# A change to a kernel

A Trainium2 kernel in raw Bass. Each change is traced through the code before it is run; then its result is given, and at the end why.

## The inputs

The reference program's inputs, by name, type and shape:

~~~text
x: float32 [4, 1024, 256]
cond_1024: float32 [4, 256]
ctx_1024: float32 [4, 77, 256]
L0_xcond_w_ada: float32 [256, 2304]
L0_xcond_b_ada: float32 [2304]
L0_xcond_w_qkv: float32 [256, 768]
L0_xcond_b_qkv: float32 [768]
L0_xcond_w_so: float32 [256, 256]
L0_xcond_b_so: float32 [256]
L0_xcond_w_q: float32 [256, 256]
L0_xcond_b_q: float32 [256]
L0_xcond_w_kv: float32 [256, 512]
L0_xcond_b_kv: float32 [512]
L0_xcond_w_co: float32 [256, 256]
L0_xcond_b_co: float32 [256]
L0_xcond_w_m1: float32 [256, 2048]
L0_xcond_b_m1: float32 [2048]
L0_xcond_w_m2: float32 [1024, 256]
L0_xcond_b_m2: float32 [256]
L1_xcond_ln_gamma: float32 [256]
L1_xcond_ln_beta: float32 [256]
L1_xcond_Wq: float32 [256, 256]
L1_xcond_Wk: float32 [256, 256]
L1_xcond_Wv: float32 [256, 256]
L1_xcond_router_W: float32 [768, 3]
L1_xcond_router_b: float32 [3]
L1_xcond_e_w1: float32 [3, 768, 512]
L1_xcond_e_b1: float32 [3, 512]
L1_xcond_e_w2: float32 [3, 512, 256]
L1_xcond_e_b2: float32 [3, 256]
L1_xcond_gate_w1: float32 [768, 256]
L1_xcond_gate_b1: float32 [256]
L1_xcond_gate_w2: float32 [256, 256]
L1_xcond_gate_b2: float32 [256]
L1_xcond_out_w: float32 [256, 256]
L1_xcond_out_b: float32 [256]
~~~

## The kernel

This version passes the check below. Parts that the changes do not touch are left out, as marked.

~~~python
from contextlib import ExitStack
import concourse.bass as bass
from concourse import mybir
F32 = mybir.dt.float32
BF16 = mybir.dt.bfloat16
ALU = mybir.AluOpType
ACT = mybir.ActivationFunctionType
AX = mybir.AxisListType
P = 128
NB, L, C = 4, 1024, 256
CB = C // P
WIN, SHIFT = 128, 64
TILES = 2
UT = TILES * WIN
UNITS = L // UT
H, D = 16, 16
SLOTS, PAIR, PAR = 4, 2, 2
# ... lines 18 to 22 left out
E = 3
RH = 2 * C
RB = RH // P
W1N = E * RH + C
W1B = W1N // P
EPS0, EPS1 = 1e-6, 1e-5
# ... lines 29 to 43 left out
       for bank, jobs in enumerate(BANK_JOBS) for i, name in enumerate(jobs)}
COLS = {}
# ... lines 46 to 54 left out
BIAS = ["so", "co", "mo", "e0", "e1", "e2", "g2"]
# ... lines 56 to 60 left out
def bass_pixart_experts(nc, x, cond, ctx_in, w_ada, b_ada, w_qkv, b_qkv, w_so, b_so, w_q, b_q, w_kv, b_kv,
# ... lines 62 to 66 left out
    with ExitStack() as stack:
# ... lines 68 to 85 left out
        MT = sb("MT", [P, CB, C])
# ... lines 87 to 91 left out
        mods = sb("mods", [P, NB, 12])
# ... lines 93 to 103 left out
        modS = sb("modS", [P, 4])
# ... lines 105 to 116 left out
        xin = sb("xin", [P, TILES, C])
        x1 = sb("x1", [P, TILES, C])
        x2 = sb("x2", [P, TILES, C])
        xnA = sb("xnA", [P, TILES, C])
        xnB = sb("xnB", [P, TILES, C])
# ... lines 122 to 134 left out
        S = prob_or_scores[:, :].rearrange("p (t h c) -> p t h c", t=TILES, h=H)
# ... lines 136 to 141 left out
        M1 = sb("M1", [P, TILES, H, 8])
# ... lines 143 to 147 left out
        hE = gT[:, :, :].rearrange("p (a k) t -> p a k t", a=2)
# ... lines 149 to 164 left out
        ew2 = gT
# ... lines 166 to 182 left out
        stats = [sem(f"ln_stats{i}") for i in range(4)]
        rstds = [sem(f"ln_rstd{i}") for i in range(4)]
        normed = [sem(f"normed{i}") for i in range(4)]
# ... lines 186 to 193 left out
        cols_loaded, ada_loaded, rows_loaded, wa_loaded = sem("cols_loaded"), sem("ada_loaded"), sem("rows_loaded"), sem("wa_loaded")
        folded_loaded, anchor_loaded, ew2_loaded, wb_loaded = sem("folded_loaded"), sem("anchor_loaded"), sem("ew2_loaded"), sem("wb_loaded")
        consts, dve_step, init_full, init_read, init_tanh = sem("consts"), sem("dve_step"), sem("init_full"), sem("init_read"), sem("init_tanh")
        silu_ready, helpers_ready, prepared, prepared_b = sem("silu_ready"), sem("helpers_ready"), sem("prepared"), sem("prepared_b")
        fold_full, fold_read = sem("fold_full"), sem("fold_read")
        fullA, readA, doneA, gatedA = sem("prepA_full"), sem("prepA_read"), sem("prepA_done"), sem("gatedA")
        fullB, readB, doneB, gatedB = sem("prepB_full"), sem("prepB_read"), sem("prepB_done"), sem("gatedB")
        mod_ready = sem("mod_ready")
        stepA, stepB = sem("prepA_step"), sem("prepB_step")
        passed = sem("passed")
        rrow = sb("rrow", [NB, E])
# ... lines 205 to 207 left out
        def wait_drained(eng, name, u):
            bank, i, n = JOB[name]
            eng.wait_ge(drained[bank], u * n + (i + 2))
# ... lines 211 to 213 left out
        def alone(eng):
            eng.sem_inc(passed, 1)
        def bank_of(name):
            return psum[JOB[name][0]]
        HEADS = [(s, j, e) for s in range(SLOTS) for j in range(PAIR) for e in range(PAR)]
        def head(s, i):
            return 8 * (i // PAR) + 2 * s + i % PAR
        col_loads = [("ada", b_ada, 9 * CB), ("qkv", b_qkv, 3 * CB), ("q", b_q, CB), ("kv", b_kv, 2 * CB), ("m1", b_m1, 2 * HJ),
                     ("gamma", gamma, CB), ("beta", beta, CB), ("e_b1", e_b1.rearrange("e r -> (e r)"), E * RB),
                     ("gate_b1", gate_b1, CB), ("cond", cond.rearrange("b c -> (b c)"), NB * CB),
                     ("e_b2", e_b2.rearrange("e c -> (e c)"), E * CB)]
# ... lines 225 to 228 left out
        ew1 = [e_w1[e].rearrange("(k p) n -> p k n", p=P) for e in range(E)]
        gw1 = blocks(gate_w1)
        def part_loads(dst, part):
            k = slice(part * CB, (part + 1) * CB)
            return [(dst[:, :, e * RH:(e + 1) * RH], ew1[e][:, k, :]) for e in range(E)] + \
                   [(dst[:, :, E * RH:W1N], gw1[:, k, :])]
        cols_loads = [(colrows[COLS[n]:COLS[n] + k, :], v.rearrange("(k p) -> k p", p=P)) for n, v, k in col_loads]
        ada_loads = [(Wada[k], w_ada[k * P:(k + 1) * P, :]) for k in range(CB)]
        def every_batch(dst, v):
            return dst, rank1(v).to_broadcast([NB, v.shape[0]])
        rows_loads = [every_batch(ada[:, :, :].rearrange("b s c -> b (s c)"), b_ada)] + \
                     [every_batch(rows[:, i, :], v) for i, v in enumerate((b_so, b_co, b_m2))]
        wa_loads = [(Wso[:, :, :], blocks(w_so)), (Wco[:, :, :], blocks(w_co)), (Wqkv[:, :, :], blocks(w_qkv)),
                    (Wkv[:, :, :], blocks(w_kv)), (Wq2[:, :, :], blocks(w_q))]
        folded_loads = [every_batch(rrow[:, :], router_b), (out_row[:, :], rank1(out_b)), (rows[0:1, BIAS.index("g2"), :], rank1(gate_b2)),
                        (Rw[:, :, :], blocks(router_w)), (outw, blocks(out_w)), (wk_sb, blocks(wk1)), (wq_sb, blocks(wq1))]
        anchor_loads = part_loads(W1an, 2)
# ... lines 246 to 253 stand in the diff
        def _(sp):
# ... lines 255 to 261 stand in the diff
                at = ((u >> 2) & 3) * L
                uu = u & 3
                first = at + uu * UT + SHIFT
                return first, first + WIN, at + ((uu + 1) & 3) * UT
            def load_x(u):
                r0, r1, r2 = spans(u)
                sp.dma_start(xin[:, 0, :], x_rows[bass.ds(r0, WIN), :]).then_inc(x_loaded, 16)
                sp.dma_start(xin[0:SHIFT, 1, :], x_rows[bass.ds(r1, SHIFT), :]).then_inc(x_loaded, 16)
                sp.dma_start(xin[SHIFT:WIN, 1, :], x_rows[bass.ds(r2, SHIFT), :]).then_inc(x_loaded, 16)
            def store_y(u):
                r0, r1, r2 = spans(u)
                sp.wait_ge(y_ready, u + 1)
                alone(sp)
                sp.dma_start(out_rows[bass.ds(r0, WIN), :], acc[:, 0, :]).then_inc(y_stored, 16)
                sp.dma_start(out_rows[bass.ds(r1, SHIFT), :], acc[0:SHIFT, 1, :]).then_inc(y_stored, 16)
                sp.dma_start(out_rows[bass.ds(r2, SHIFT), :], acc[SHIFT:WIN, 1, :]).then_inc(y_stored, 16)
            def load_wm2():
# ... lines 279 to 301 stand in the diff
                load_ctx(b + 1)
                with sp.Fori(0, UNITS - 1) as r:
                    u = b * UNITS + r
                    wait_drained(sp, "so", u + 1)
                    alone(sp)
# ... lines 307 to 309 left out
                wait_full(sp, "mo", u)
                alone(sp)
                load_wm2()
                wait_drained(sp, "so", u + 1)
                alone(sp)
                load_x(u + 2)
                store_y(u)
            sp.wait_ge(wm2_loaded, 16 * (NB + 1))
            sp.wait_ge(y_stored, 48 * NB * UNITS + 16)
            sp.wait_ge(x_loaded, 48 * (NB * UNITS + 2))
            sp.wait_ge(ctx_loaded, 16 * (NB + 1))
        @block.tensor
        def _(pe):
            def prep_weights():
                pe.wait_ge(consts, 9)
                pe.wait_ge(cols_loaded, 16 * len(cols_loads))
                pe.transpose(psum[0][:, 0:NCOL], colrows[:, :], ident[0:NCOL, 0:NCOL]).then_inc(init_full, 1)
                pe.wait_ge(silu_ready, 1)
                pe.wait_ge(ada_loaded, 16 * CB)
# ... lines 329 to 334 left out
                pe.wait_ge(wa_loaded, 16 * len(wa_loads))
# ... lines 336 to 347 left out
            def fold_bank(name):
                n = FOLD_JOBS.index(name)
                if n == 0:
                    pe.wait_ge(init_read, 9)
                if n >= 3:
                    pe.wait_ge(fold_read, n - 2)
                return psum[5 + n % 3]
            def fold_gates(b):
                bk = fold_bank(f"G{b}")
                for g in range(2):
                    m = pe.matmul(bk[:, g * C:(g + 1) * C], onehot[:, b, :], ada[:, 3 * g + 2, :], start=True, stop=True)
                m.then_inc(fold_full, 1)
            def fold_mlp_gates(n):
                bk = fold_bank(f"M{n}")
                for i in range(2):
# ... lines 363 to 369 stand in the diff
                m.then_inc(fold_full, 1)
                bk = fold_bank("r1")
                pe.wait_ge(fold_read, FOLD_JOBS.index("r0") + 1)
                for b in range(NB):
                    m = pe.matmul(bk[:, b * E:(b + 1) * E], onehot[:, b, :], rrow[:, :], start=True, stop=True)
                m.then_inc(fold_full, 1)
            def fold_expert_biases():
                for name, es in (("b01", (0, 1)), ("b2", (2,))):
                    bk = fold_bank(name)
                    for e in es:
                        for k in range(CB):
                            col = COLS["e_b2"] + e * CB + k
                            m = pe.matmul(bk[0:1, (e % 2) * C:(e % 2 + 1) * C], cols[:, col:col + 1], outw[:, k, :],
# ... lines 383 to 388 stand in the diff
                        for h in range(CB):
                            m = pe.transpose(bk[:, h * C + k * P:h * C + (k + 1) * P], w[:, k, h * P:(h + 1) * P], ident[:, :])
                    m.then_inc(fold_full, 1)
            def fold_qk():
                bk = fold_bank("MT")
                pe.wait_ge(fold_read, FOLD_JOBS.index("wq") + 1)
                for c in range(CB):
                    for h in range(CB):
                        m = pe.matmul(bk[:, c * C:(c + 1) * C], wkT[:, h, c * P:(c + 1) * P], wqT[:, h, :], start=(h == 0), stop=(h == CB - 1))
                m.then_inc(fold_full, 1)
            def fold_anchor():
                bk = fold_bank("anchor")
                pe.wait_ge(anchor_loaded, 16 * len(anchor_loads))
                for n in range(W1B):
                    for k in range(CB):
                        m = pe.matmul(bk[:, n * NB:(n + 1) * NB], W1an[:, k, n * P:(n + 1) * P], condT[:, k, :],
                                      start=(k == 0), stop=(k == CB - 1))
                m.then_inc(fold_full, 1)
            def fold_turn_second(e):
                pe.wait_ge(ew2_loaded, 16 if e < 2 else 32)
                src = e * RB if e < 2 else 0
                for h in range(CB):
                    bk = fold_bank(f"t{e}{h}")
                    for k in range(RB):
                        m = pe.transpose(bk[:, k * P:(k + 1) * P], ew2[:, src + k, h * P:(h + 1) * P], ident[:, :])
                    m.then_inc(fold_full, 1)
            def fold_second(e):
                pe.wait_ge(fold_read, FOLD_JOBS.index(f"t{e}1") + 1)
                for k2 in range(RB // 2):
                    bk = fold_bank(f"p{e}{k2}")
                    for k in (2 * k2, 2 * k2 + 1):
                        for h in range(CB):
                            m = pe.matmul(bk[:, (k % 2) * C:(k % 2 + 1) * C], e2T[h][:, k * P:(k + 1) * P], outw[:, h, :],
                                          start=(h == 0), stop=(h == CB - 1))
                    m.then_inc(fold_full, 1)
# ... lines 424 to 440 left out
            def prep_b_context(b):
# ... lines 442 to 445 left out
                for c in range(CB):
                    for k in range(CB):
                        m = pe.matmul(psum[3][:, C + c * LC:C + (c + 1) * LC], MT[:, k, c * P:(c + 1) * P], ctxT[:, k, :],
                                      start=(k == 0), stop=(k == CB - 1))
                m.then_inc(fullB, 1)
            def prep_b_evidence(b, n):
                if n == 0:
                    pe.wait_ge(readB, b * 5 + 1)
# ... lines 454 to 462 left out
            def turn(name, src, u, sem_, per):
                wait_free(pe, name, u)
                bk = bank_of(name)
                for t in range(TILES):
                    pe.wait_ge(sem_, u * per + (t + 1))
                    for f in range(CB):
                        m = pe.transpose(bk[:, f * UT + t * P:f * UT + (t + 1) * P], src[:, t, f * P:(f + 1) * P], ident[:, :])
                m.then_inc(full[JOB[name][0]], 1)
# ... lines 471 to 492 left out
            def a_k(u):
                wait_drained(pe, "ln1", u)
# ... lines 495 to 515 left out
            def a_turn_probs(t, s, u):
                pe.wait_ge(probs, u * (TILES * SLOTS) + (t * SLOTS + s + 1))
# ... lines 518 to 521 left out
            def a_values(t, s, u):
                if s == 0:
                    wait_free(pe, f"pv{t}", u)
                wait_drained(pe, f"p{t}{s}", u)
                for i in range(HPS):
                    h = head(s, i)
                    m = pe.matmul(psum[4][:, h * DV:(h + 1) * DV], probT[:, s, i, :], va[:, t, h, :], start=True, stop=True)
                if s == SLOTS - 1:
                    m.then_inc(full[4], 1)
# ... lines 531 to 548 left out
            def a_cross_scores(t, s, u):
                if t == 0 and s == 0:
                    wait_drained(pe, "q2", u)
                wait_free(pe, f"c{t}{s}", u)
                r = slice(32 * s, 32 * s + 32)
                for j in range(PAIR):
                    m = pe.matmul(psum[s][:, j * PAR * LC:(j + 1) * PAR * LC].rearrange("p (e k) -> p e k", e=PAR),
                                  q2T[r, j, t * P:(t + 1) * P], kc[r, :, j, :], start=True, stop=True)
                m.then_inc(full[s], 1)
            def a_turn_picked(t, s, u):
                if s % 2 == 0:
                    pe.wait_ge(picked, u * (TILES * 2) + (2 * t + s // 2 + 1))
                wait_free(pe, f"y{t}{s}", u)
                for i in range(HPS):
                    m = pe.transpose(psum[s][0:LC, i * P:(i + 1) * P], Dx[:, t, s * HPS + i, :], ident[:, :])
                m.then_inc(full[s], 1)
            def a_cross_values(t, s, u):
                if s == 0:
                    wait_free(pe, f"xv{t}", u)
                wait_drained(pe, f"y{t}{s}", u)
                for i in range(HPS):
                    h = head(s, i)
                    m = pe.matmul(psum[4][:, h * DV:(h + 1) * DV], probT[0:LC, s, i, :], vc[:, h, :], start=True, stop=True)
                if s == SLOTS - 1:
                    m.then_inc(full[4], 1)
            def b_hidden(j, u):
                name = f"m{j}"
                if j == 0:
                    wait_drained(pe, "ln3", u)
# ... lines 578 to 594 left out
            def b_turn_normed(u):
                turn("ln4", xnB, u, normed[3], TILES)
            def b_proto_scores(u):
                wait_drained(pe, "ln4", u)
                wait_free(pe, "ps", u)
                for t in range(TILES):
                    for k in range(CB):
                        m = pe.matmul(psum[7][:, t * (LC + E):(t + 1) * (LC + E)], nxT[:, k, t * P:(t + 1) * P], GpR[:, k, :],
# ... lines 603 to 610 left out
            def b_router(u):
                wait_free(pe, "rt", u)
                for t in range(TILES):
                    m = pe.matmul(psum[7][:, t * E:(t + 1) * E], wT[:, t * P:(t + 1) * P], Vp[:, W1N:W1N + E], start=True, stop=True)
# ... lines 615 to 631 left out
            def b_second(e, blocks_, u):
                name = f"e{e}"
                for k in blocks_:
# ... lines 635 to 639 left out
                    for t in range(TILES):
                        m = pe.matmul(psum[7][:, t * C:(t + 1) * C], hE[:, e % 2, k, t * P:(t + 1) * P], W2p[:, e * RB + k, :],
                                      start=False, stop=(k == RB - 1), skip_group_check=True)
                    if k == RB - 1:
# ... lines 644 to 649 left out
            def first_unit(u):
# ... lines 651 to 656 left out
                a_v(0, u)
                a_v(1, u)
                context_values(0)
# ... lines 660 to 708 stand in the diff
                pe.wait_ge(wb_loaded, 16 * (len(wb_loads) + len(evidence_loads)))
                pe.wait_ge(prepared_b, 1)
            def both(ua, ub, first=None, last=None):
                a_k(ua)
                if first is not None:
                    for name in ("hg", "h21", "g2"):
                        wait_drained(pe, name, ub - 1)
                    alone(pe)
                    prep_b_context(first)
                if last is not None:
                    context_turned(last)
                a_q(ua)
                if first is not None:
                    prep_b_evidence(first, 0)
                    prep_b_evidence(first, 1)
                a_v(0, ua)
                if last is not None:
                    context_keys(last)
                if first is not None:
                    prep_b_evidence(first, 2)
# ... lines 729 to 744 stand in the diff
                b_hidden(1, ub)
                a_turn_probs(0, 2, ua)
                a_turn_probs(0, 3, ua)
# ... lines 748 to 750 left out
                if first is not None:
                    pe.wait_ge(gatedB, first * HJ + HJ)
# ... lines 753 to 757 left out
                a_values(0, 0, ua)
                a_values(0, 1, ua)
                b_hidden(4, ub)
                a_values(0, 2, ua)
                a_values(0, 3, ua)
# ... lines 763 to 768 left out
                a_values(1, 0, ua)
                a_values(1, 1, ua)
                b_down(4, ub)
                a_values(1, 2, ua)
                a_values(1, 3, ua)
                b_hidden(5, ub)
                a_turn_outputs("o1", on, "pv1", ua)
                if last is not None:
# ... lines 777 to 785 left out
                for s in range(SLOTS):
                    a_cross_scores(0, s, ua)
                a_cross_scores(1, 0, ua)
                a_cross_scores(1, 1, ua)
                b_turn_normed(ub)
                a_cross_scores(1, 2, ua)
                a_cross_scores(1, 3, ua)
                b_proto_scores(ub)
                b_first_nx("h00", 0, ub)
# ... lines 795 to 797 left out
                b_first_evidence("h00", 0, ub)
# ... lines 799 to 804 left out
                for s in range(SLOTS):
                    a_turn_picked(0, s, ua)
                b_first("h20", 2 * RH, ub)
                a_cross_values(0, 0, ua)
                a_cross_values(0, 1, ua)
# ... lines 810 to 836 left out
        def _(act):
            def copy_job(dst, name, u, view=None):
                wait_full(act, name, u)
                act.activation(dst, bank_of(name)[:, :] if view is None else view, ACT.Copy).then_inc(drained[JOB[name][0]], 1)
# ... lines 841 to 852 left out
            def a_modulate(name, mod, u):
                if name == "ln1":
                    act.wait_ge(mod_ready, u + 1)
# ... lines 856 to 867 left out
            def a_exp(t, s, u):
                wait_drained(act, f"s{t}{s}", u)
                act.activation(prob[:, s], prob[:, s], ACT.Exp, scale=float(D) ** -0.5).then_inc(probs, 1)
# ... lines 871 to 881 left out
            def a_cross_exp(t, half, u):
                act.wait_ge(shifted, u * (TILES * SLOTS) + (2 * (2 * t + half) + 2))
# ... lines 884 to 893 left out
            def b_tanh_first(name, dst, d0, n0, u):
                i = FIRST_ORDER.index(name)
# ... lines 896 to 901 left out
                for n in range(2):
                    o = dst[:, d0 + n, :]
# ... lines 904 to 908 left out
            def b_modulate(u):
                modulate(hB, "ln3", u, lambda f: modB[:, f:f + 1], lambda f: modB[:, CB + f:CB + f + 1])
# ... lines 911 to 925 left out
            def stage_a(u):
                a_modulate("ln1", modS, u)
                a_keys(u)
                a_copy_values(u)
                for s in range(SLOTS):
                    a_exp(0, s, u)
                for s in range(SLOTS):
                    a_copy_turned(0, s, u, "p")
                for s in range(SLOTS):
                    a_exp(1, s, u)
                for s in range(SLOTS):
# ... lines 937 to 940 left out
                for t in range(TILES):
                    for s in range(SLOTS):
                        a_copy_scores(t, s, u)
                for t in range(TILES):
                    a_cross_exp(t, 0, u)
                    a_cross_exp(t, 1, u)
                    for s in range(SLOTS):
                        a_copy_turned(t, s, u, "y", LC)
                a_copy_outputs("o2", oT2, u)
# ... lines 950 to 959 stand in the diff
                b_tanh_mlp(0, ub)
                a_exp(0, 3, ua)
                a_copy_values(ua)
# ... lines 963 to 967 left out
                for s in range(SLOTS):
                    a_exp(1, s, ua)
# ... lines 970 to 979 left out
                if last is not None:
# ... lines 981 to 983 left out
                for s in range(SLOTS):
# ... lines 985 to 992 left out
                b_tanh_first("h00", hE[:, 0], 0, 0, ub)
                b_route_exp(ub)
                b_tanh_first("h01", hE[:, 0], 2, 2, ub)
                a_cross_exp(0, 0, ua)
                b_tanh_first("h10", hE[:, 1], 0, 4, ub)
                a_cross_exp(0, 1, ua)
                b_tanh_first("h11", hE[:, 1], 2, 6, ub)
                for s in range(SLOTS):
                    a_copy_turned(0, s, ua, "y", LC)
                b_tanh_first("h20", hE[:, 0], 0, 8, ub)
                a_cross_exp(1, 0, ua)
                a_cross_exp(1, 1, ua)
                b_tanh_first("h21", hE[:, 0], 2, 10, ub)
                for s in range(SLOTS):
# ... lines 1007 to 1016 left out
            with act.Fori(0, NB) as b:
                both(b * UNITS + 1, b * UNITS, first=b)
# ... lines 1019 to 1023 left out
        def _(pool):
            def rstd_of(i, eps, u):
                pool.wait_ge(stats[i], u * 4 + 4)
                alone(pool)
                pool.tensor_scalar(vare[i][:, :], mv[i][:, :, 1], eps, None, ALU.add).then_inc(rstds[i], 1)
                pool.wait_ge(rstds[i], u * 2 + 1)
                pool.tensor_tensor(rstd[i][:, :], vare[i][:, :], neghalf[:, :], ALU.pow).then_inc(rstds[i], 1)
            def a_shift(t, s, u):
                pool.wait_ge(topk, u * TOPK_PER_UNIT + (topk_base(t, s) + HPS))
                g = slice(s * HPS, (s + 1) * HPS)
                pool.tensor_tensor(Dx[:, t, g, :], S[:, t, g, :], M1[:, t, g, 0:1].to_broadcast([P, HPS, LC]), ALU.subtract)\
                    .then_inc(shifted, 1)
            def gate_a(b):
                for n, (dst, w) in enumerate(((Wso_g, Wso), (Wco_g, Wco))):
                    for k in range(CB):
                        pool.tensor_tensor(dst[:, k, :], w[:, k, :], Gall[:, bass.ds((b & 3) * 3 + n, 1), :]
# ... lines 1040 to 1045 left out
            def cross(u):
                for t in range(TILES):
                    for s in range(SLOTS):
                        a_shift(t, s, u)
# ... lines 1050 to 1056 stand in the diff
                rstd_of(2, EPS0, ub)
                if first is not None:
                    gate_b(first)
                if last is not None:
                    wait_full(pool, "co", ub)
                    alone(pool)
                    gate_a(last)
                rstd_of(1, EPS0, ua)
                rstd_of(3, EPS1, ub)
# ... lines 1066 to 1071 left out
            pool.memset(va[:, :, :, :], 1.0).then_inc(consts, 1)
            pool.memset(vc[:, :, :], 1.0).then_inc(consts, 1)
            pool.memset(bias3[:, :, :], 0.0).then_inc(consts, 1)
            pool.wait_ge(consts, 8)
# ... lines 1076 to 1081 stand in the diff
            pool.wait_ge(prepared_b, 1)
            with pool.Fori(0, NB) as b:
                both(b * UNITS + 1, b * UNITS, first=b)
                with pool.Fori(1, UNITS - 1) as r:
# ... lines 1086 to 1089 left out
        def _(dve):
# ... lines 1091 to 1100 left out
            def three_parts(np_, r0, r1):
                n = r1 - r0
                cur = rows[0:np_, r0:r1, :]
                part, rest = split_b[0:np_, 0:n, :], split[0:np_, 0:n, :]
                for p in range(3):
                    chain(dve.tensor_copy(part, cur))
                    chain(dve.tensor_copy(bias3[32 * p:32 * p + np_, r0:r1, :], part))
                    if p < 2:
                        chain(dve.tensor_tensor(rest, cur, part, ALU.subtract))
                        cur = rest
            def prep_weights():
# ... lines 1112 to 1125 left out
                dve.tensor_scalar(siluT[:, :, :], siluT[:, :, :], 0.5, None, ALU.mult).then_inc(silu_ready, 1)
                for n, col in enumerate((COLS["qkv"] + 2 * CB, COLS["kv"] + CB)):
                    chain(dve.tensor_copy(bv4[:, n], cols[:, col:col + CB].rearrange("p (k a) -> p k a", a=1).to_broadcast([P, CB, NB])))
                chain(dve.tensor_scalar(b1half[:, :], cols[:, COLS["m1"]:COLS["m1"] + HJ], 0.5, None, ALU.mult))
# ... lines 1130 to 1135 stand in the diff
                    v = ada[:, s0:s1, :].rearrange("b s c -> b (s c)")
                    read_job(1 + n, lambda: dve.tensor_tensor(v, psum[1 + n][0:NB, 0:(s1 - s0) * C], v, ALU.add))
                so_co = rows[:, 0:2, :].rearrange("b n c -> b (n c)")
                read_job(6, lambda: dve.tensor_tensor(so_co, psum[6][0:NB, :], so_co, ALU.add))
                def read_mods():
                    v = psum[7][:, 0:12 * NB].rearrange("p (n b) -> p b n", b=NB)
                    for n, one in enumerate((1.0, 0.0, 1.0, 0.0, 1.0, 0.0)):
                        i = dve.tensor_scalar(mods[:, :, n * CB:(n + 1) * CB], v[:, :, n * CB:(n + 1) * CB], one, None, ALU.add)
# ... lines 1144 to 1150 left out
            def prep_bias_rows():
                three_parts(NB, 0, 3)
                dve.tensor_copy(M2[0:1, 2, 0:1], rows[0:1, 0, 0:1]).then_inc(prepared, 1)
            def read_fold(name, *ops):
                n = FOLD_JOBS.index(name)
# ... lines 1156 to 1158 left out
                ops[-1](psum[5 + n % 3]).then_inc(fold_read, 1)
            def fold_gates(b):
                read_fold(f"G{b}", lambda bk: dve.tensor_copy(Gall[:, b * 3:b * 3 + 2, :].rearrange("p g c -> p (g c)"), bk[:, :]))
            def fold_mlp_gates(n):
                read_fold(f"M{n}", *[lambda bk, i=i: dve.tensor_scalar(Gall[:, (2 * n + i) * 3 + 2, :], bk[:, i * C:(i + 1) * C], 0.5, None, ALU.mult)
                                     for i in range(2)])
            def fold_router():
                dve.wait_ge(folded_loaded, 16 * len(folded_loads))
                dve.tensor_copy(GpR[:, :, LC:LC + E], Rw[:, 0:CB, :])
                read_fold("r0", lambda bk: dve.tensor_tensor(rrow[:, :], bk[0:NB, 0:E], rrow[:, :], ALU.add))
                read_fold("r1", lambda bk: dve.tensor_copy(rbias_all[:, :, :].rearrange("p b e -> p (b e)"), bk[:, 0:NB * E]))
            def fold_expert_biases():
                dve.wait_ge(folded_loaded, 16 * len(folded_loads))
                e0 = BIAS.index("e0")
                read_fold("b01", *[lambda bk, e=e: dve.tensor_tensor(rows[0:1, e0 + e, :], bk[0:1, e * C:(e + 1) * C], out_row[:, :], ALU.add)
                                   for e in range(2)])
                read_fold("b2", lambda bk: dve.tensor_tensor(rows[0:1, e0 + 2, :], bk[0:1, 0:C], out_row[:, :], ALU.add))
                dve.wait_ge(fold_read, FOLD_JOBS.index("b2") + 1)
                chain(dve.tensor_scalar(rows[0:1, e0:e0 + E, :], rows[0:1, e0:e0 + E, :], 0.5, None, ALU.mult))
            def fold_turn_qk():
                for name, w in (("wk", wkT), ("wq", wqT)):
                    read_fold(name, lambda bk: dve.tensor_copy(w[:, :, :].rearrange("p h c -> p (h c)"), bk[:, :]))
            def fold_qk():
                read_fold("MT", lambda bk: dve.tensor_copy(MT[:, :, :].rearrange("p h c -> p (h c)"), bk[:, :]))
            def fold_anchor():
                def read(bk):
                    v = bk[:, 0:W1B * NB].rearrange("p (n b) -> p b n", b=NB)
                    b1 = cols[:, COLS["e_b1"]:COLS["e_b1"] + W1B]
                    for b in range(NB):
                        i = dve.tensor_tensor(betas[:, b, :], v[:, b, :], b1, ALU.add)
                    return i
                read_fold("anchor", read)
            def fold_turn_second(e):
                for h in range(CB):
                    read_fold(f"t{e}{h}", lambda bk: dve.tensor_copy(e2T[h], bk[:, :]))
            def fold_second(e):
                for k2 in range(RB // 2):
                    k = e * RB + 2 * k2
                    read_fold(f"p{e}{k2}", lambda bk: dve.tensor_scalar(W2p[:, k:k + 2, :].rearrange("p k c -> p (k c)"), bk[:, :], 0.25, None, ALU.mult))
            def prepared_for_b():
                dve.wait_ge(wb_loaded, 16 * (len(wb_loads) + len(evidence_loads)))
                dve.tensor_scalar(Wg2[:, :, :], Wg2[:, :, :], 0.5, None, ALU.mult).then_inc(prepared_b, 1)
            def prep_a(b):
                bb = b & 3
                dve.tensor_copy(modC[:, :], mods[:, bass.ds(bb, 1), 4:8].rearrange("p a n -> p (a n)")).then_inc(stepA, 1)
# ... lines 1204 to 1221 left out
            def prep_b(b):
                dve.tensor_copy(modB[:, :], mods[:, bass.ds(b, 1), 8:12].rearrange("p a n -> p (a n)")).then_inc(stepB, 1)
# ... lines 1224 to 1229 left out
            def prep_b_context(b):
# ... lines 1231 to 1233 left out
                dve.tensor_copy(GpR[:, :, 0:LC], psum[3][:, C:C + CB * LC].rearrange("p (k c) -> p k c", k=CB)).then_inc(readB, 1)
            def prep_b_evidence(b, k):
# ... lines 1236 to 1238 left out
                dve.tensor_copy(Vp[:, c0:c1], psum[(7, 6, 5, 3)[k]][0:LC, 0:c1 - c0]).then_inc(readB, 1)
            def ln_stats(i, src, u):
                for t in range(TILES):
                    dve.bn_stats(stat[i][:, t, :], src[:, t, :]).then_inc(stats[i], 1)
                dve.wait_ge(stats[i], u * 4 + 2)
                alone(dve)
                for t in range(TILES):
                    dve.bn_aggr(mv[i][:, t, :], stat[i][:, t, :]).then_inc(stats[i], 1)
            def ln_apply(i, src, dst, u):
                dve.wait_ge(rstds[i], u * 2 + 2)
                dve.wait_ge(stats[i], u * 4 + 4)
                for t in range(TILES):
                    dve.tensor_scalar(dst[:, t, :], src[:, t, :], mv[i][:, t, 0:1], rstd[i][:, t:t + 1], ALU.subtract, ALU.mult)\
                       .then_inc(normed[i], 1)
# ... lines 1253 to 1263 left out
            def a_subtract(t, s, u):
                dve.wait_ge(row_max, u * (TILES * SLOTS) + (t * SLOTS + s + 1))
# ... lines 1266 to 1285 left out
            def a_topk(t, s, u, steps=(0, 1, 2, 3)):
                if 0 in steps:
                    wait_drained(dve, f"c{t}{s}", u)
                base = u * TOPK_PER_UNIT + topk_base(t, s)
                if 0 in steps:
                    alone(dve)
                def phase(n, one):
                    if n not in steps:
                        return
                    for i in range(HPS):
                        if n and i % 2 == 0:
                            dve.wait_ge(topk, base + ((n - 1) * HPS + i + 2))
                            alone(dve)
                        one(s * HPS + i).then_inc(topk, 1)
                phase(0, lambda h: dve.max(M1[:, t, h, :], S[:, t, h, :]))
                phase(1, lambda h: dve.match_replace(K[:, h, :], M1[:, t, h, :], S[:, t, h, :], KNOCKED))
                phase(2, lambda h: dve.max(M2[:, h, :], K[:, h, :]))
                phase(3, lambda h: dve.match_replace(K[:, h, :], M2[:, h, :], K[:, h, :], KNOCKED))
# ... lines 1304 to 1309 left out
            def b_swiglu(j, u):
                name = f"m{j}"
                w = tb_of(name)
                dve.wait_ge(tanh_done, u * len(TANH_ORDER) + (TANH_ORDER.index(name) + 1))
# ... lines 1314 to 1318 left out
            def b_silu(name, dst, d0, u):
                wait_drained(dve, name, u)
                o = dst[:, d0:d0 + 2, :].rearrange("p k t -> p (k t)")
                dve.scalar_tensor_tensor(o, tb[tb_of(name)][:, :], 1.0, o, ALU.add, ALU.mult).then_inc(gated, 1)
            def b_proto_shift(u):
                wait_full(dve, "ps", u)
                both = psum[7][:, 0:TILES * (LC + E)].rearrange("p (t c) -> p t c", t=TILES)
                v = both[:, :, 0:LC]
                dve.tensor_reduce(pm[:, :], v, AX.X, ALU.max).then_inc(proto_max, 1)
                dve.tensor_tensor(rn[:, :, :], both[:, :, LC:LC + E], rbias[:, :].rearrange("p (a e) -> p a e", a=1).to_broadcast([P, TILES, E]), ALU.add)\
# ... lines 1329 to 1340 left out
            def b_route_shift(u):
                wait_full(dve, "rt", u)
                v = psum[7][:, 0:TILES * E].rearrange("p (t c) -> p t c", t=TILES)
# ... lines 1344 to 1349 left out
                dve.tensor_tensor(rl[:, :, :], rl[:, :, :], rm[:, :].rearrange("p (t a) -> p t a", a=1).to_broadcast([P, TILES, E]),
                                  ALU.subtract).then_inc(route_steps, 1)
            def b_route_norm(u):
# ... lines 1353 to 1357 left out
                dve.tensor_tensor(rp[:, :, :], rl[:, :, :], rs[:, :].rearrange("p (t a) -> p t a", a=1).to_broadcast([P, TILES, E]),
# ... lines 1359 to 1378 left out
                dve.tensor_tensor(flat(acc), flat(x2), flat(acc), ALU.add).then_inc(y_ready, 1)
            def a_load(u):
                dve.wait_ge(x_loaded, u * 48 + 48)
# ... lines 1382 to 1429 stand in the diff
                ln_apply(0, xin, xnA, u + 1)
                a_topk(1, 3, u)
# ... lines 1432 to 1441 stand in the diff
                wait_drained(dve, "co", u)
            def both(ua, ub, first=None, last=None):
                ln_stats(2, x2, ub)
                if first is not None:
                    prep_b_context(first)
                if last is not None:
                    context_turned(last)
                a_bias_queries(ua)
                ln_apply(2, x2, xnB, ub)
                if first is not None:
                    prep_b(first)
                if last is not None:
                    prep_a(last)
                if first is not None:
                    prep_b_evidence(first, 0)
                    prep_b_evidence(first, 1)
                if last is not None:
                    context_keys(last)
                if first is not None:
                    prep_b_evidence(first, 2)
                    prep_b_evidence(first, 3)
                if last is not None:
                    context_values(last)
                a_softmax(0, range(SLOTS), ua)
# ... lines 1466 to 1475 left out
                a_residual(x1, xin, "so", ua)
                wait_drained(dve, "so", ua)
                ln_stats(1, x1, ua)
                b_swiglu(6, ub)
                ln_apply(1, x1, xnA, ua)
# ... lines 1481 to 1483 left out
                ln_stats(3, x2, ub)
                a_topk(0, 0, ua, (0, 1))
                ln_apply(3, x2, xnB, ub)
                a_topk(0, 0, ua, (2, 3))
                a_topk(0, 1, ua, (0, 1))
                b_proto_shift(ub)
                a_topk(0, 1, ua, (2, 3))
                b_proto_norm(ub)
# ... lines 1492 to 1499 stand in the diff
                a_topk(1, 0, ua)
                a_pick(0, 1, ua)
                a_topk(1, 1, ua)
                b_silu("h10", hE[:, 1], 0, ub)
                b_mix(0, ub)
                a_norm_input(ua + 1)
                b_silu("h11", hE[:, 1], 2, ub)
                a_topk(1, 2, ua)
                wait_full(dve, "ln2", ua)
                ln_apply(0, xin, xnA, ua + 1)
                a_topk(1, 3, ua)
                b_silu("h20", hE[:, 0], 0, ub)
# ... lines 1512 to 1515 left out
                b_silu("h21", hE[:, 0], 2, ub)
                b_silu("hg", gs, 0, ub)
# ... lines 1518 to 1523 left out
                alone(dve)
            prep_weights()
            first_unit(0)
            with dve.Fori(0, NB) as b:
                both(b * UNITS + 1, b * UNITS, first=b)
# ... lines 1529 to 1553 left out
~~~

## The check

Each version is built for the chip and then run in the instruction-level simulator with its race detector on. The run must end, and the outputs must be finite and agree with the reference within bounds. A version can fail by a data race, a semaphore race, a deadlock, NaN or inf, wrong values, a read of memory that it has not written, or a refusal by the build. The simulator fills memory that was never written with NaN and refuses most reads of bytes that still belong to an earlier tile. The race detector takes semaphore waits and drains, with what follows from them, as order. Queue order serves between TensorE's matmuls and transposes, except in the row-tile case below; on another engine it does not order a compute instruction's write after an earlier compute instruction's read, whatever the distance. It also counts as data races, when nothing orders them, two engines on one PSUM bank and 32-partition quadrant, reads included; two matmuls from different row tiles of one tiling mode into one bank and quadrant; and two Pool instructions in which different Q7 cores both read or both write the same 16 partitions, the cores being counted from each operand's start partition. A wait on an engine's compute instruction covers its earlier compute instructions. Most reads of SBUF or PSUM bytes last written under another tensor's name are refused, padding included.

## Change 1, to the kernel above

~~~diff
--- before.py
+++ after.py
@@ -246,8 +246,8 @@
         wb_loads = [(Wm1[:, :, :], blocks(w_m1)), (Wg2[:, :, :], blocks(gate_w2)), (Wv1[:, :, :], blocks(wv1))] + part_loads(W1nx, 0)
         evidence_loads = part_loads(W1ev, 1)
         e2_rows = e_w2.rearrange("e (k p) n -> p (e k) n", p=P)
-        FOLD_JOBS = ["G1", "G2", "G3", "M0", "M1", "r0", "r1", "b01", "b2", "wk", "wq", "MT", "anchor"] + \
-                    [f"{x}{e}{i}" for e in range(E) for x in "tp" for i in range(CB)]
+        FOLD_JOBS = ["wk", "wq", "MT"] + [f"{x}{e}{i}" for e in range(E) for x in "tp" for i in range(CB)] + \
+                    ["b01", "b2", "G1", "G2", "G3", "r0", "r1", "M0", "M1", "anchor"]
         assert RB // 2 == CB
         block = stack.enter_context(nc.Block())
         @block.sync
@@ -255,7 +255,7 @@
             for s in (*drained, mixed):
                 sp.sem_inc(s, 1)
             sp.sem_inc(y_stored, 16)
-            for loads, loaded in ((cols_loads, cols_loaded), (ada_loads, ada_loaded), (rows_loads, rows_loaded), (wa_loads, wa_loaded)):
+            for loads, loaded in ((cols_loads, cols_loaded), (ada_loads, ada_loaded)):
                 for dst, src in loads:
                     sp.dma_start(dst, src).then_inc(loaded, 16)
             def spans(u):
@@ -279,23 +279,26 @@
                 sp.dma_start(Wm2_g[:, :, :], blocks(w_m2)).then_inc(wm2_loaded, 16)
             def load_ctx(b):
                 sp.dma_start(ctx_sb[:, :], ctx_rows[bass.ds((b & 3) * LC, LC), :]).then_inc(ctx_loaded, 16)
-            load_ctx(0)
             load_x(0)
-            for loads, loaded in ((folded_loads, folded_loaded), (anchor_loads, anchor_loaded)):
+            for loads, loaded in ((rows_loads, rows_loaded), (wa_loads, wa_loaded)):
                 for dst, src in loads:
                     sp.dma_start(dst, src).then_inc(loaded, 16)
+            load_ctx(0)
+            for dst, src in folded_loads:
+                sp.dma_start(dst, src).then_inc(folded_loaded, 16)
             sp.dma_start(ew2[:, :, :], e2_rows[:, 0:2 * RB, :]).then_inc(ew2_loaded, 16)
-            for dst, src in wb_loads:
-                sp.dma_start(dst, src).then_inc(wb_loaded, 16)
+            for loads, loaded in ((anchor_loads, anchor_loaded), (wb_loads, wb_loaded)):
+                for dst, src in loads:
+                    sp.dma_start(dst, src).then_inc(loaded, 16)
+            sp.wait_ge(fold_read, FOLD_JOBS.index("t01") + 1)
+            sp.dma_start(ew2[:, 0:RB, :], e2_rows[:, 2 * RB:3 * RB, :]).then_inc(ew2_loaded, 16)
             wait_drained(sp, "so", 0)
             load_x(1)
+            sp.wait_ge(fold_read, FOLD_JOBS.index("b2") + 1)
+            load_wm2()
             sp.wait_ge(fold_read, FOLD_JOBS.index("anchor") + 1)
             for dst, src in evidence_loads:
                 sp.dma_start(dst, src).then_inc(wb_loaded, 16)
-            sp.wait_ge(fold_read, FOLD_JOBS.index("t01") + 1)
-            sp.dma_start(ew2[:, 0:RB, :], e2_rows[:, 2 * RB:3 * RB, :]).then_inc(ew2_loaded, 16)
-            sp.wait_ge(fold_read, len(FOLD_JOBS))
-            load_wm2()
             with sp.Fori(0, NB) as b:
                 sp.wait_ge(fullA, b * 3 + 1)
                 alone(sp)
@@ -363,7 +366,6 @@
                     m = pe.matmul(bk[:, i * C:(i + 1) * C], onehot[:, 2 * n + i, :], ada[:, 8, :], start=True, stop=True)
                 m.then_inc(fold_full, 1)
             def fold_router():
-                pe.wait_ge(folded_loaded, 16 * len(folded_loads))
                 bk = fold_bank("r0")
                 for k in range(CB):
                     m = pe.matmul(bk[0:NB, 0:E], condT[:, k, :], Rw[:, 2 * CB + k, :], start=(k == 0), stop=(k == CB - 1))
@@ -383,6 +385,7 @@
                                           start=(k == 0), stop=(k == CB - 1))
                     m.then_inc(fold_full, 1)
             def fold_turn_qk():
+                pe.wait_ge(folded_loaded, 16 * len(folded_loads))
                 for name, w in (("wk", wk_sb), ("wq", wq_sb)):
                     bk = fold_bank(name)
                     for k in range(CB):
@@ -660,49 +663,50 @@
                 pe.wait_ge(readA, 3)
                 for s in range(SLOTS):
                     a_scores(0, s, u)
-                fold_gates(1)
+                fold_turn_qk()
                 for s in range(SLOTS):
                     a_turn_probs(0, s, u)
-                fold_gates(2)
+                fold_qk()
                 for s in range(SLOTS):
                     a_scores(1, s, u)
-                fold_gates(3)
-                for s in range(SLOTS):
-                    a_values(0, s, u)
-                fold_mlp_gates(0)
+                fold_turn_second(0)
+                a_values(0, 0, u)
+                a_values(0, 1, u)
+                fold_second(0)
+                a_values(0, 2, u)
+                a_values(0, 3, u)
+                fold_turn_second(1)
                 for s in range(SLOTS):
                     a_turn_probs(1, s, u)
-                fold_mlp_gates(1)
-                for s in range(SLOTS):
-                    a_values(1, s, u)
-                fold_router()
+                fold_second(1)
+                a_values(1, 0, u)
+                a_values(1, 1, u)
+                fold_turn_second(2)
+                a_values(1, 2, u)
+                a_values(1, 3, u)
+                fold_second(2)
                 a_turn_outputs("o1", on, "pv1", u)
                 fold_expert_biases()
                 pe.wait_ge(prepared, 1)
                 pe.wait_ge(gatedA, 4)
                 a_project("o1", oT, "so", Wso_g, u)
-                fold_turn_qk()
-                fold_qk()
+                for b in range(1, NB):
+                    fold_gates(b)
                 a_turn_query(u)
+                fold_router()
                 a_query(u)
+                for n in range(2):
+                    fold_mlp_gates(n)
+                for s in range(SLOTS):
+                    a_cross_scores(0, s, u)
+                for s in range(SLOTS):
+                    a_cross_scores(1, s, u)
+                fold_anchor()
                 for t in range(TILES):
                     for s in range(SLOTS):
-                        a_cross_scores(t, s, u)
-                fold_anchor()
-                fold_turn_second(0)
-                for s in range(SLOTS):
-                    a_turn_picked(0, s, u)
-                fold_second(0)
-                for s in range(SLOTS):
-                    a_cross_values(0, s, u)
-                fold_turn_second(1)
-                fold_second(1)
-                fold_turn_second(2)
-                for s in range(SLOTS):
-                    a_turn_picked(1, s, u)
-                fold_second(2)
-                for s in range(SLOTS):
-                    a_cross_values(1, s, u)
+                        a_turn_picked(t, s, u)
+                    for s in range(SLOTS):
+                        a_cross_values(t, s, u)
                 a_turn_input(u + 1)
                 a_turn_outputs("o2", on2, "xv1", u)
                 a_project("o2", oT2, "co", Wco_g, u)
@@ -729,16 +733,16 @@
                     prep_b_evidence(first, 3)
                 a_scores(0, 0, ua)
                 a_scores(0, 1, ua)
+                if first is not None:
+                    pe.wait_ge(readB, first * 5 + 5)
+                turn("ln3", xnB, ub, normed[2], TILES)
                 if last is not None:
                     context_values(last)
                 a_v(1, ua)
                 a_scores(0, 2, ua)
-                if first is not None:
-                    pe.wait_ge(readB, first * 5 + 5)
                 if last is not None:
                     pe.wait_ge(readA, last * 3 + 3)
                 a_scores(0, 3, ua)
-                turn("ln3", xnB, ub, normed[2], TILES)
                 a_turn_probs(0, 0, ua)
                 b_hidden(0, ub)
                 a_turn_probs(0, 1, ua)
@@ -950,10 +954,10 @@
             def both(ua, ub, first=None, last=None):
                 a_modulate("ln1", modS, ua)
                 a_keys(ua)
-                a_exp(0, 0, ua)
                 if first is not None:
                     act.wait_ge(doneB, first + 1)
                 b_modulate(ub)
+                a_exp(0, 0, ua)
                 a_exp(0, 1, ua)
                 a_copy_turned(0, 0, ua, "p")
                 a_exp(0, 2, ua)
@@ -1050,7 +1054,6 @@
                         if (t, s) == (1, 1):
                             rstd_of(0, EPS0, u + 1)
             def stage_a(u):
-                rstd_of(0, EPS0, u)
                 rstd_of(1, EPS0, u)
                 cross(u)
             def both(ua, ub, first=None, last=None):
@@ -1076,6 +1079,7 @@
             pool.affine_select(out=ident[:, :], in_=ident[:, :], compare_op=ALU.not_equal, fill=1.0, base=0,
                                pattern=[[-1, P]], channel_multiplier=1).then_inc(consts, 1)
             pool.wait_ge(consts, 9)
+            rstd_of(0, EPS0, 0)
             pool.wait_ge(init_read, 9)
             gate_a(0)
             stage_a(0)
@@ -1130,6 +1134,9 @@
                 for e, m in enumerate((maskE, maskO)):
                     chain(dve.tensor_scalar(kbias[:, e, :], cols[:, COLS["qkv"] + CB:COLS["qkv"] + 2 * CB], m[:, 0:1], None, ALU.mult))
                 dve.tensor_copy(condT[:, :, :], cond_cols).then_inc(helpers_ready, 1)
+                a_load(0)
+                ln_stats(0, xin, 0)
+                ln_apply(0, xin, xnA, 0)
                 dve.wait_ge(rows_loaded, 16 * len(rows_loads))
                 for n in range(5):
                     s0, s1 = 2 * n, min(2 * n + 2, 9)
@@ -1382,48 +1389,48 @@
             def a_norm_input(u):
                 a_load(u)
                 ln_stats(0, xin, u)
-                if not isinstance(u, int) or u > 0:
-                    wait_drained(dve, "ln1", u - 1)
-                    alone(dve)
+                wait_drained(dve, "ln1", u - 1)
+                alone(dve)
                 dve.tensor_copy(modS[:, :], mods[:, bass.ds((u >> 2) & 3, 1), 0:4].rearrange("p a n -> p (a n)")).then_inc(mod_ready, 1)
             def first_unit(u):
-                a_norm_input(u)
-                ln_apply(0, xin, xnA, u)
+                dve.tensor_copy(modS[:, :], mods[:, 0, 0:4]).then_inc(mod_ready, 1)
+                prep_bias_rows()
                 context_turned(0)
                 a_bias_queries(u)
                 context_keys(0)
                 context_values(0)
                 a_softmax(0, range(SLOTS), u)
-                fold_gates(1)
-                fold_gates(2)
+                fold_turn_qk()
+                fold_qk()
                 a_softmax(1, range(SLOTS), u)
-                fold_gates(3)
+                fold_turn_second(0)
+                fold_second(0)
                 a_normalise(0, "pv0", on, 0, u)
-                fold_mlp_gates(0)
-                fold_mlp_gates(1)
-                prep_bias_rows()
+                fold_turn_second(1)
+                fold_second(1)
+                fold_turn_second(2)
                 a_normalise(1, "pv1", on, 1, u)
                 wait_drained(dve, "pv1", u)
                 for count in (full[4], drained[4]):
                     dve.sem_inc(count, 1)
-                fold_router()
+                fold_second(2)
                 fold_expert_biases()
                 a_residual(x1, xin, "so", u)
                 wait_drained(dve, "so", u)
                 ln_stats(1, x1, u)
-                fold_turn_qk()
+                for b in range(1, NB):
+                    fold_gates(b)
                 ln_apply(1, x1, xnA, u)
-                fold_qk()
-                three_parts(1, BIAS.index("e0"), len(BIAS))
+                fold_router()
+                for n in range(2):
+                    fold_mlp_gates(n)
                 for s in range(SLOTS):
                     a_topk(0, s, u)
                 a_pick(0, 0, u)
                 a_topk(1, 0, u)
                 a_pick(0, 1, u)
+                a_topk(1, 1, u)
                 fold_anchor()
-                fold_turn_second(0)
-                a_topk(1, 1, u)
-                fold_second(0)
                 a_norm_input(u + 1)
                 a_topk(1, 2, u)
                 wait_full(dve, "ln2", u)
@@ -1432,10 +1439,7 @@
                 a_pick(1, 0, u)
                 a_pick(1, 1, u)
                 a_normalise(2, "xv0", on2, 0, u)
-                fold_turn_second(1)
-                fold_second(1)
-                fold_turn_second(2)
-                fold_second(2)
+                three_parts(1, BIAS.index("e0"), len(BIAS))
                 a_normalise(3, "xv1", on2, 1, u)
                 prepared_for_b()
                 a_residual(x2, x1, "co", u)
@@ -1492,8 +1496,8 @@
                 a_topk(0, 2, ua)
                 b_route_shift(ub)
                 a_topk(0, 3, ua, (0, 1))
+                b_silu("h00", hE[:, 0], 0, ub)
                 b_route_norm(ub)
-                b_silu("h00", hE[:, 0], 0, ub)
                 a_topk(0, 3, ua, (2, 3))
                 b_silu("h01", hE[:, 0], 2, ub)
                 a_pick(0, 0, ua)
~~~

### Trace

1. Hunks in order.
   - FOLD_JOBS is reordered, so each job's fold_read index changes, and with it the bank 5+n%3 of most jobs.
   - SP: rows and wa loads follow load_x(0). The second ew2 load and load_wm2 move earlier, and load_wm2 now waits only for b2.
   - PE: the folded_loaded wait moves from fold_router to fold_turn_qk. Folds are respread over first_unit. In `both`, ln3 and the readB wait move up.
   - ACT: b_modulate precedes exp(0,0).
   - Pool: rstd_of(0) for unit 0 precedes the init_read wait.
   - DVE: unit 0's load and norm go inside prep_weights, and the modS copy and prep_bias_rows come first. Folds are respread, three_parts(e0..) is late, and b_silu h00 precedes b_route_norm.

2. Fold indices: wk 0, wq 1, MT 2, t00 3, t01 4, p00 5, p01 6, t10 7, t11 8, p10 9, p11 10, t20 11, t21 12, p20 13, p21 14, b01 15, b2 16, G1..G3 17..19, r0 20, r1 21, M0 22, M1 23, anchor 24. PE issues qk, MT, t0, p0, t1, p1, t2, p2, biases, G, router, M, anchor. DVE reads in exactly that order. The count is 25, and each name is used once on each side.

3. Does the interleave deadlock early? PE runs scores(0), then wk and wq. DVE finishes softmax(0) and reads them. PE turns probs(0), which needs only ACT's exps, then `pe.wait_ge(fold_read, 2)` for MT. DVE's MT read holds softmax(1) back, but MT precedes scores(1) on PE. Then t00 needs fold_read 1 and t01 needs 2. DVE reads both after softmax(1). p00 waits for 5, which those reads supply. DVE then reads p00 and p01 before normalise(0), and PE issues p0 before values(0,2), so nothing closes a loop.

4. The middle: t10 needs 5 and t11 needs 6 (p00 read). DVE reads them after normalise(0), and values(0,3) is ahead of them on PE. p1 waits for 9, which holds after t11. t20 needs 9 and t21 needs 10, plus ew2_loaded 32. SP issues that second load after fold_read 5, with nothing later in front of it. DVE reads t2 before normalise(1), and PE issues t2 before values(1,2). p2 waits for 13, and DVE has passed that point. No cycle.

5. The end: b01 needs 13 and b2 needs 14. G3 needs 17, which is b2 read. DVE reads b2 before the residual and G1 after it. "so" is issued on PE before G1. r0 needs 18. DVE reads the gates ahead of ln_apply(1), and PE issues the gates ahead of a_turn_query. r1 waits for 21, r0's read. M1 needs 21. Anchor needs 22 and sits after cross_scores(1,3), while DVE reads it after topk(1,1), whose scores are already issued. It closes.

6. Fold banks are 5, 6 and 7. n=0 waits for init_read 9, and PE queue order carries this to n=1 and 2. From n=3 the guard names the previous reader of the same bank. Unit 0's printed A traffic is in psum[s] and psum[4]; the bank table is left out, but the passing version already ran folds in 5..7 across the same stretch.

7. Could the ew2 reload overwrite live rows? It fills 0:RB after t01 is read, and e=1 reads RB:2*RB. Transposes of e=0 finished before their full count. The e2T rewrite for t10 waits on PE's t10, which follows the p01 matmuls, and MATMULs complete in order. Closed.

8. load_wm2 after b2: `outw`, `wk_sb` and `wq_sb` are last used by b2 and wq. p21 precedes b2, so e2T is dead too. Later folds read ada, rrow, Rw, condT, onehot and W1an. Where these sit, rrow apart, is in omitted lines. Nothing printed puts them inside Wm2_g, and evidence_loads still waits for the anchor. The count stays at one load before the loop.

9. folded_loaded: PE's first reader is now wk, and the wait stands there. Rw and outw come later on the same queue. DVE keeps its own waits for Rw, out_row and router_b. SP issues folded and ew2 before its first fold_read wait.

10. The early norm: DVE waits for x_loaded 48, and load_x(0) has no wait before it. ln_stats raises stats[0] to 4. Pool, past consts 9, makes rstds 2 without needing init_read, so DVE's ln_apply is released. Pool's old call is removed, so the count is not doubled. SP's rows loads need nothing from DVE. No cycle.

11. Removing the ln_stats wait between the mods write and the modS copy: is `mods[:, 0, 0:4]` read unordered behind the read_mods instructions? The Trainium skill says DVE's drain does not make a same-engine read-after-write safe. The lines after read_mods are left out. Yet prep_a(0) is absent from the printed first_unit and from the printed call list, so its place must be omitted code, apparently there, and it opens with a read of mods. That would need an ordering of its own. The same point covers rows[:, 0:2] written by job 6 and read by three_parts. Likely ordered, not proved by a printed line.

12. prep_bias_rows writes bias3, memset by Pool. DVE has seen init_full, which follows PE's consts 9, which follows Pool's wait for consts 8. Its copies are chained before `prepared`. The late three_parts for e0.. comes before prepared_b, which PE awaits before stage B, and its rows e0 to e2 were scaled after the fold_read wait. The homes of split, split_b and e2T are left out. Their new times overlap self-attention and the last picks, and no printed line shows a shared buffer.

13. Moving ln3 before a_v(1): could ln3 share v1's bank? In the passing order ln3 would then have waited for ACT's a_copy_values, which follows b_tanh_mlp(0), which needs ln3. That would have hung, so the banks differ. The readB 5 wait goes with it and still precedes scores(0,3). DVE supplies evidence 3 before softmax. readA still stands before scores(0,3).

14. ACT b_modulate first: it needs ln3, hence normed[2] and doneB. DVE's ln_apply(2) and prep_b precede softmax and need no exp. Pool does rstd_of(2) first. PE reaches ln3 after scores(0,1), without any exp. hB's earlier readers on PE precede this ln3 transpose. The loop is not closed.

15. b_silu h00 before b_route_norm: ACT runs tanh h00, then route_exp, and neither needs route_norm. h00 remains the first silu, and b_mix is later. Fine.

16. a_norm_input now always waits for ln1 of u-1. Its first call is u=1, and unit 0's ln1 is drained by then. modS shapes are [P,4] on both sides.

17. Weighing: every printed count and cycle agrees. The riskiest new access is the modS copy right after read_mods, resting on omitted lines that apparently already hold prep_a(0). Next come the hidden homes of e2T, wkT and split. For the early Wm2 load, `sp.wait_ge(fold_read, FOLD_JOBS.index("b2") + 1)` covers the last use of outw. The forecast is a pass, and a data race is the likeliest alternative.

Verdict before the run: it passes the check (chance of passing: 74 in 100).

### Result

The version passed the check.

## Why change 1 passed

A near version failed with a data race:

~~~text
PsumBankConflict: PSUM bank conflict (core 0): DVE READ(bank5) and the earlier PE WRITE(bank5) both use PSUM bank 5, partitions 0-31, and nothing orders them: the earlier instruction is PE instruction #388 and engine DVE is only synchronized with PE instructions through #377.
Prior Instruction I-913 :  PE Matmult wait:S[normed2]>=R[PE_tmp_910] out=[dt.float32@bank5_set+128:[[512, 128], [1, 128]]] in=[dt.float32@ident_set:[[128, 128], [1, 128]], dt.float32@xnB_set+256:[[512, 128], [1, 128]]] start_tensor_calc=True stop_tensor_calc=True is_transpose=True tile_size=(128, 128) tile_position=(0, 0) 
[cut]
~~~

From that version to this one:

~~~diff
--- before.py
+++ after.py
@@ -734,4 +734,6 @@
                 a_scores(0, 0, ua)
                 a_scores(0, 1, ua)
+                if first is not None:
+                    pe.wait_ge(readB, first * 5 + 5)
                 turn("ln3", xnB, ub, normed[2], TILES)
                 if last is not None:
@@ -739,6 +741,4 @@
                 a_v(1, ua)
                 a_scores(0, 2, ua)
-                if first is not None:
-                    pe.wait_ge(readB, first * 5 + 5)
                 if last is not None:
                     pe.wait_ge(readA, last * 3 + 3)
~~~

The fragile place is the earlier `turn("ln3", xnB, ub, normed[2], TILES)`. The message shows its transpose from `xnB` writing bank 5. The expert-evidence preparation uses that bank too: DVE copies `Vp` from `psum[(7, 6, 5, 3)[k]]`, which is bank 5 at k = 2.

The turn's own waits do not cover that read. DVE issues `ln_apply(2, x2, xnB, ub)` before the evidence copies, so `normed[2]` can be met while they are pending. The evidence copies are counted in `readB`: the context copy makes it 1 and the bank 5 copy 4, counted from first * 5. The line `pe.wait_ge(readB, first * 5 + 5)` before the turn therefore covers that copy.

The near version had this wait only after `a_scores(0, 2, ua)`, behind the turn. Its run reports a DVE read and PE instruction #388 on bank 5, with DVE synchronized only through #377. The message does not print the DVE instruction; it is likely the k = 2 copy. The message and the check give the rule: two engines on one bank and quadrant must be ordered. The Trainium skill's PSUM page says such an overlap raises PSUM_COLLISION on the chip. Unordered, the transpose could also overwrite evidence not yet copied.

The trace in hindsight. The forecast was right. The fold_read arithmetic recounts correctly: 25 jobs, with waits 5, 9 and 13 ahead of the second-weight products. Step 13 came nearest to the deciding place. It noted "The readB 5 wait goes with it", but tested only a bank shared with v1 and the wait's place before scores(0,3). It never asked whether ln3's bank holds evidence that DVE still reads, and step 17 named the modS copy as the riskiest access instead. Steps 6, 8, 11 and 12 rested partly on left-out lines, and step 11's place for prep_a(0) was a guess. The pass settles, for the checker, the doubts about the ordering of `mods` and `rows` and about hidden buffer sharing.

To carry over. When a PE job is moved earlier across a wait, list every other user of its PSUM bank, including one-off preparation jobs counted on another semaphore, and check that the wait for their reads still stands before the job's first write.
